# A change to a kernel

A Trainium2 kernel in raw Bass. Each change is traced through the code before it is run; then its result is given, and at the end why.

## The inputs

From the reference program:

~~~python
kernel_name = 'mk_conv_attn_hybrid_d2_conv_nchw128_r2_a4537f'
~~~

The reference program's inputs, by name, type and shape:

~~~text
x: float32 [4, 64, 32, 32]
L0_conv_ln1_w: float32 [64]
L0_conv_ln1_b: float32 [64]
L0_conv_qkv_w: float32 [192, 64]
L0_conv_proj_w: float32 [64, 64]
L0_conv_proj_b: float32 [64]
L0_conv_ln2_w: float32 [64]
L0_conv_ln2_b: float32 [64]
L0_conv_fc1_w: float32 [128, 64]
L0_conv_fc1_b: float32 [128]
L0_conv_fc2_w: float32 [64, 128]
L0_conv_fc2_b: float32 [64]
L1_attn_Wq: float32 [512, 64]
L1_attn_Wk: float32 [512, 64]
L1_attn_Wv: float32 [512, 64]
L1_attn_Wu: float32 [64, 512]
L1_attn_bu: float32 [64]
L1_ffn_W: float32 [64, 64]
L1_ffn_V: float32 [64, 64]
L1_ffn_gamma: float32 [64]
L1_ffn_beta: float32 [64]
~~~

## The kernel

This version passes the check below. Parts that the changes do not touch are left out, as marked.

~~~python
from contextlib import ExitStack
import concourse.bass as bass
from concourse import mybir
F32 = mybir.dt.float32
BF16 = mybir.dt.bfloat16
I32 = mybir.dt.int32
ALU = mybir.AluOpType
ACT = mybir.ActivationFunctionType
AX_X = mybir.AxisListType.X
P = 128
B, C, N = 4, 64, 1024
HALF = N // 2
H0 = 4
HD = C // H0
HP = P // H0
KT = N // P
PARTS = 3
RUNS = (((0, 2), (1, 1), (2, 0)), ((0, 1), (1, 0)), ((0, 0),))
TERMS = sum(len(r) for r in RUNS)
KQ = TERMS * HD
QT = KT // 2
ROWS = H0 * QT
PIECES = ROWS * 2
UNITS = KT * 2
H1 = 8
W = 32
TQ = 4
TG = HALF // TQ
NG = P // (H1 * TQ)
GU = TG // NG
GK = W + TQ
BLOCKS = HALF // W
BK = 2 * W
BQ = H1 * W
PAD = W - 1
XW = HALF + W
STAGES = 8
TOKS = 4
BPS = BLOCKS // STAGES
UPS = GU // STAGES
GSEL = 2
UPG = GU // GSEL
L = 16
CH = HALF // L
COLS = B * CH
WARM = 12
ALL_PASSES = 2 * CH
START_TOL = 2.0 ** -18
GRAM_LIMIT = 4.0
VECTORS = ["ln1_w", "ln1_b", "proj_b", "ln2_w", "ln2_b", "fc1_b", "fc2_b", "attn_b", "gamma", "beta"]
FIRST = {"mean_c": P, "vectors": len(VECTORS), "wq": P, "wk": P, "wv": P}
REST = {"ident": P, "mean_all": P, "shift_half": P, "den_select": P, "window_mask": 2 * UPS * GK, "block_mask": BPS * BQ,
        "block_ones": P, "part_scale": 4, "wproj": C, "wfc1": 2 * P, "wfc2": C, "w_in": P, "v_rec": P}
EARLY = {"w1q": H1 * C, "w1k": H1 * C, "w1v": H1 * C, "w1u": H1 * C, "unit_select": UPG * P}
def layernorm_stages(b, which):
    return [(n, b, which) for n in ("ln_mean", "ln_square", "ln_var", "ln_scale")]
def project_stages(b):
    return [*layernorm_stages(b, 1), ("project", b), ("split", b)]
def max_stages(b, half, units):
    pieces = [("max_piece", b, half, i) for i in range(PIECES)]
    per = -(-PIECES // (units - 1))
    out = [pieces[i * per:(i + 1) * per] for i in range(units - 1)]
    return out + [[("max_neg", b, half), ("max_rows", b, half), ("max_parts", b, half)]]
def mlp_stages(b):
    return [("den", b), ("den_exp", b), ("o_norm", b), ("proj", b), *layernorm_stages(b, 2), ("fc1", b), ("fc2", b)]
def window_stages(b):
    out = [("keys", b), ("round", b)]
    for h in range(H1):
        out.append(("queries", b, h))
        if h:
            out.append(("round_query", b, h - 1))
    out += [("tokens", b, 0), ("round_query", b, H1 - 1)] + [("tokens", b, r) for r in range(1, TOKS)]
    out += [("windows", b, r) for r in range(STAGES)]
    out += [("win_max", b), ("win_rows", b), ("win_parts", b), ("blk_scores", b, 0), ("blk_mask", b, 0)]
    for r in range(STAGES):
        if r + 1 < STAGES:
            out.append(("blk_scores", b, r + 1))
        out.append(("blk_den", b, r))
        if r + 1 < STAGES:
            out.append(("blk_mask", b, r + 1))
        out.append(("blk_out", b, r))
    return out + [("unify", b, h) for h in range(0, H1, 2)]
def rest_stages(b):
    return [*mlp_stages(b), *layernorm_stages(b, 3), *window_stages(b), *layernorm_stages(b, 4), ("wx", b)]
def attend_stages(b):
    out = []
    for half in range(2):
        if half == 0:
            ahead = max_stages(b, 1, KT)
        else:
            ahead = max_stages(b + 1, 0, KT) if b + 1 < B else [[] for _ in range(KT)]
        for j in range(KT):
            u = half * KT + j
            pieces = ahead[j]
            for h in range(H0):
                out += [("scores", b, u, h), *pieces[len(pieces) * h // H0:len(pieces) * (h + 1) // H0]]
            if u:
                out.append(("values", b, u - 1))
    return out + [("values", b, UNITS - 1)]
ROOM = {"ln_mean": 3.0, "ln_square": 2.0, "ln_var": 3.0, "ln_scale": 2.0, "den": 3.0, "den_exp": 2.0, "o_norm": 3.0,
        "proj": 2.0, "fc1": 3.0, "fc2": 3.0, "keys": 3.0, "round": 0.0, "round_query": 0.0, "queries": 1.0, "tokens": 1.0, "windows": 1.0,
        "win_max": 4.0, "win_rows": 3.0, "win_parts": 3.0, "blk_scores": 1.0, "blk_mask": 0.5, "blk_den": 1.0, "blk_out": 0.5,
        "unify": 0.25, "wx": 1.0}
def merged(main, other, room, start=0):
    out, done, total = [], 0, 0.0
    for i, x in enumerate(main):
        out.append(x)
        share = sum(room) * max(0, i + 1 - start) / (len(main) - start)
        while done < len(other) and total + room[done] <= share + 1e-6:
            total += room[done]
            out.append(other[done])
            done += 1
    return out + other[done:]
LAST_CUT = 2
def order_of_stages():
    out = [*project_stages(0), ("products",), *(x for unit in max_stages(0, 0, 2) for x in unit)]
    for b in range(B):
        main = attend_stages(b)
        first = project_stages(b + 1) if b + 1 < B else []
        other = rest_stages(b - 1) if b else []
        start = 3 * len(first)
        if first:
            main[:start] = [y for i, x in enumerate(main[:start]) for y in ([x, first[i // 3]] if i % 3 == 2 else [x])]
            start += len(first)
        if b + 1 == B:
            cut = other.index(("blk_scores", b - 1, LAST_CUT))
            end = other.index(("ln_mean", b - 1, 4))
            other, late, norm = other[:cut], other[cut:end], other[end:end + 4]
        out += merged(main, other, [ROOM.get(name, 1.0) for name, *_ in other], start)
    early = mlp_stages(B - 1)
    out += merged(late, early, [1.0] * len(early))
    for x, y in zip(norm, layernorm_stages(B - 1, 3)):
        out += [x, y]
    return out + [("wx", B - 2), *window_stages(B - 1), *layernorm_stages(B - 1, 4), ("wx", B - 1)]
def build(nc, a, out):
    with ExitStack() as ctx:
        def sb(name, shape, dt=F32):
            return ctx.enter_context(nc.sbuf_tensor(name, shape, dt))
        def sem(name):
            return ctx.enter_context(nc.semaphore(name))
# ... lines 141 to 155 left out
        unit_sel = sb("unit_sel", [PARTS * 2 * UPG, UPG, P], BF16)
        abd = sb("abd", [P, H1, P])
        gbd = sb("gbd", [P, H1, P])
        X = sb("X", [P, B, HALF])
# ... lines 160 to 171 left out
        QX = [x[0:KQ + PARTS, :, :, :] for x in QX_all]
        KX = [x[0:KQ + PARTS, :, :, :] for x in KX_all]
        VT = [sb(f"VT{i}", [P, KT, H0, HP]) for i in range(2)]
# ... lines 175 to 180 left out
        rlog = sb("rlog", [P, 2, HALF])
        probs = sb("probs", [P, 2, H0, HALF])
        o_sb = sb("o_sb", [P, 2, HALF])
        rden = sb("rden", [P, 2, HALF])
        rstep = sb("rstep", [P, 2, HALF])
# ... lines 186 to 188 left out
        x2s = [sb(f"x2_{i}", [P, HALF]) for i in range(2)]
# ... lines 190 to 195 left out
        xbd = sb("xbd", [P, XW, 2])
# ... lines 197 to 199 left out
        s_win = zs[:, TG * H1 * TQ // 2:].rearrange("p (s k) -> p s k", k=GK)
        y1 = zs[:, 0:H1 * TG * TQ].rearrange("p (h t q) -> p h t q", h=H1, q=TQ)
        x_tok = sb("x_tok", [P, BLOCKS, P])
        neg_m1 = sb("neg_m1", [P, GSEL, PARTS, 2 * UPG])
# ... lines 204 to 206 left out
        m1_part = sb("m1_part", [PARTS * 2 * UPG, GSEL, P], BF16)
        p1 = sb("p1", [P, 2, BPS * BQ])
        x3 = sb("x3", [P, B, HALF])
        wx = sb("wx", [P, L, B, CH])
        ys = probs[:, 0, :, :].rearrange("p a n -> p (a n)").rearrange("p (s b c) -> p s b c", s=L, b=B)
# ... lines 212 to 215 left out
        flag = sb("flag", [1, 2], I32)
        res = probs[:, 1, :, :]
        S = ctx.enter_context(nc.psum_tensor("S", [P, 2, 512], F32))
        O = ctx.enter_context(nc.psum_tensor("O", [P, 512], F32))
        R = ctx.enter_context(nc.psum_tensor("R", [P, 3, 512], F32))
        M = ctx.enter_context(nc.psum_tensor("M", [P, 2, 512], F32))
        scratch = nc.dram_tensor("qk_scratch", [B, 2, 2, PARTS, HD, H0, HALF], BF16, kind="Internal").ap()
        names = """x0_in first_in x_in rest_in early_in fills pool_fills ones_rows unit_sel_done abd_mm gbd_mm abd_done
# ... lines 224 to 227 left out
            fc1_mm gelu_done fc2_mm x2_done
            shift_mm xbd_a xbd_pad xbd_cast z_mm z_copied z_cast tok_mm tok_copied
            sw_mm sw_masked sw_max m1_rep m1_t m1_h m1_r m1_m m1_done
            s1_mm p1_exp p1_masked den1_mm den1_log rden1_done den1_prod rden1_new pv1_mm y1_done fin_mm x3_done
            wx_mm wx_copied bn_part bn_own bn_mm bn_mean bn_shift bn_sq bn_var bn_log bn_rstd bn_a bn_b bn_done
            gram_mm gram_sum gram_share ydiff_m pre_mm y_done ends_mm y0_moved y0_done ydiff_a ydiff_b
            dmax_t flag_a flag_b xpre_mm xy_done xends_mm xy0_done res_done out_done""".split()
        g = {n: sem(n) for n in names}
        def half_rows(h):
            return slice(h * C, (h + 1) * C)
        timeline = order_of_stages()
        lns = [a for name, *a in timeline if name == "ln_mean"]
        affine = [a for a in lns if a[1] in (1, 2)]
        def ln_no(b, which):
            return lns.index([b, which])
        def ln_in(b, which):
            return {1: X[:, b, :], 2: x1[:, :], 3: x2s[b % 2][:, :], 4: x3[:, b, :]}[which]
        def apart(b, which=2):
            return b == B - 1 and which in (2, 3)
        def ln_bufs(b, which):
            return last_ln if apart(b, which) else own_ln
        def ln_bank(b, which, i):
            return M[:, i, :] if apart(b, which) else R[:, i + (which == 4), :]
        def ln_dst(b, which):
            return ln_bufs(b, which)["ln_d"] if which < 3 or (b, which) == (B - 2, 4) else xh[:, :]
        def pair(b):
            return M[:, 0:2, :] if apart(b) else R[:, 0:2, :]
        def single(b):
            return S[:, 0, :] if apart(b) else R[:, 2, :]
        def recip_bufs(b):
            return (last_rlog, last_rden, last_rstep) if apart(b) else (rlog[:, :, :], rden[:, :, :], rstep[:, :, :])
        own_ln = {"ln_d": ln_d[:, :], "ln_q": ln_q[:, :], "ln_l": ln_l[:, :], "ln_r": ln_r[:, :]}
        def run(stages):
            for name, *args in timeline:
                if name in stages:
                    stages[name](*args)
        block = ctx.enter_context(nc.Block())
        @block.sync
        def _(sp):
            def load_x(b0, b1, signal):
                for half in range(2):
                    sp.dma_start(X[half_rows(half), b0:b1, :],
                                 a["x"][b0:b1, :, half * HALF:(half + 1) * HALF].rearrange("b c n -> c b n")).then_inc(g[signal], 16)
            load_x(0, 1, "x0_in")
            sp.dma_start(pack["first"][:], a["first"]).then_inc(g["first_in"], 16)
            sp.dma_start(pack["early"], a["early"]).then_inc(g["early_in"], 16)
            sp.dma_start(pack["rest"][:], a["rest"]).then_inc(g["rest_in"], 16)
            load_x(1, B, "x_in")
            def relayout(b):
                sp.wait_ge(g["qk_lo"], b + 1)
                for half in range(2):
                    sp.dma_start(scratch[b, half].rearrange("q r d h n -> (d h) (q r) n"),
                                 qk_rows[half_rows(half), :, :]).then_inc(g["qk_dram"], 16)
                sp.wait_ge(g["qk_dram"], 32 * (b + 1))
                if b >= 2:
                    sp.wait_ge(g["st_mm"], H0 * UNITS * (b - 1))
                row = 0
                for run_ in RUNS:
                    rows = len(run_) * HD
                    for q, dst in enumerate((QX[b % 2], KX[b % 2])):
                        p0 = run_[0][0] if q == 0 else PARTS - 1 - run_[0][1]
                        sp.dma_start(dst[row:row + rows, :, :, :].rearrange("p a h n -> p a (h n)"),
                                     scratch[b, :, q, p0:p0 + len(run_)].rearrange("a r d h n -> (r d) a (h n)")
                                     ).then_inc(g["qk_in"], 16)
                    row += rows
            def shift_rows(b, half):
                sp.wait_ge(g["mx_done"], 2 * b + half + 1)
                for p in range(PARTS):
                    sp.dma_start(QX[b % 2][KQ + p:KQ + p + 1, half, :, :].rearrange("o h (t n) -> o (h t) n", n=P),
                                 mx_part[p * ROWS:(p + 1) * ROWS, :]).then_inc(g["shift_in"], 16)
            run({"split": relayout, "max_parts": shift_rows})
            sp.wait_ge(g["res_done"], 1)
            for half in range(2):
                sp.dma_start(out[:, :, half * HALF:(half + 1) * HALF].rearrange("b c n -> c b n"),
                             res[half_rows(half), :, :]).then_inc(g["out_done"], 16)
            sp.wait_ge(g["out_done"], 32)
        @block.gpsimd
        def _(pool):
            nc.gpsimd.memset(eps[:], 1e-5).then_inc(g["pool_fills"], 1)
            for i in range(2):
                nc.gpsimd.memset(VT[i][:], 0.0).then_inc(g["pool_fills"], 1)
            pool.wait_ge(g["pool_fills"], 3)
            for i in range(2):
                nc.gpsimd.memset(VT[i][:, :, :, HD:HD + 1], 1.0).then_inc(g["pool_fills"], 1)
            nc.gpsimd.memset(xbd[:], 0.0)
            nc.gpsimd.memset(y0[:], 0.0).then_inc(g["pool_fills"], 1)
            for i in range(2):
                pool.wait_ge(g["pool_fills"], 6 + i)
                nc.gpsimd.memset(KX[i][KQ:KQ + PARTS, :, :, :], 1.0).then_inc(g["pool_fills"], 1)
        @block.tensor
        def _(pe):
            mm = nc.tensor.matmul
            def ln_mean(b, which):
# ... lines 321 to 324 left out
                    pe.wait_ge(g["x_in"], 32)
                elif which == 2:
                    pe.wait_ge(g["x1_done"], b + 1)
                elif which == 3:
                    pe.wait_ge(g["x2_done"], b + 1)
                elif which == 4:
                    pe.wait_ge(g["x3_done"], b + 1)
                mm(ln_bank(b, which, 0), t["mean_c"], ln_in(b, which), start=True, stop=True).then_inc(g["ln_mean"], 1)
            def ln_var(b, which):
                pe.wait_ge(g["ln_sq"], ln_no(b, which) + 1)
                mm(ln_bank(b, which, 1), t["mean_c"], ln_bufs(b, which)["ln_q"], start=True, stop=True).then_inc(g["ln_var"], 1)
            def project(b):
                pe.wait_ge(g["ln_out"], affine.index([b, 1]) + 1)
                mm(R[:, 0, :], t["wq"], x_ln[:], start=True, stop=True)
                mm(R[:, 1, :], t["wk"], x_ln[:], start=True, stop=True).then_inc(g["qk_mm"], 1)
# ... lines 340 to 344 left out
            def max_piece(b, half, i):
# ... lines 346 to 349 left out
                if i == 0:
                    pe.wait_ge(g["qk_in"], 16 * 2 * len(RUNS) * (b + 1))
                    if hn:
                        pe.wait_ge(g["mx_r"], hn)
# ... lines 354 to 357 left out
            def max_rows(b, half):
                pe.wait_ge(g["negmax"], 2 * b + half + 1)
                mm(M[0:PARTS * ROWS, 0, 0:P], neg_max[:], t["ident"], start=True, stop=True).then_inc(g["negmax_t"], 1)
# ... lines 361 to 392 left out
            def proj(b):
                pe.wait_ge(g["o_normed"], b + 1)
                if b + 2 < B:
                    pe.wait_ge(g["v_copied"], b + 3)
                for half in range(2):
                    last = mm(single(b)[half_rows(half), :], t["wproj"], o_norm[:, half, :], start=True, stop=True)
                last.then_inc(g["proj_mm"], 1)
            def fc1(b):
                pe.wait_ge(g["ln_out"], affine.index([b, 2]) + 1)
                for half in range(2):
                    last = mm(pair(b)[:, half, :], t["wfc1"][:, half, :], x_ln[:], start=True, stop=True)
                last.then_inc(g["fc1_mm"], 1)
            def fc2(b):
                pe.wait_ge(g["gelu_done"], b + 1)
                for half in range(2):
                    last = mm(single(b)[half_rows(half), :], t["wfc2"], hid[:, half, :], start=True, stop=True)
                last.then_inc(g["fc2_mm"], 1)
            def keys(b):
                pe.wait_ge(g["ln_norm"], ln_no(b, 3) + 1)
                mm(R[:, 2, 0:PAD], t["shift_half"], xh[:, HALF - PAD:HALF], start=True, stop=True).then_inc(g["shift_mm"], 1)
# ... lines 413 to 420 left out
            def tokens(b, r):
# ... lines 422 to 430 left out
                last.then_inc(g["tok_mm"], 1)
            def windows(b, r):
                if r == 0:
                    pe.wait_ge(g["unit_sel_done"], 1)
# ... lines 435 to 438 left out
                else:
                    pe.wait_ge(g["sw_masked"], b * STAGES + r - 2)
                for k in range(UPS):
                    for gi in range(NG):
# ... lines 443 to 445 left out
                last.then_inc(g["sw_mm"], 1)
            def win_rows(b):
                pe.wait_ge(g["m1_rep"], b + 1)
                for gs in range(GSEL):
                    last = mm(R[0:PARTS * 2 * UPG, 2, gs * P:(gs + 1) * P], neg_m1[:, gs, :, :], t["ident"], start=True, stop=True)
                last.then_inc(g["m1_t"], 1)
            def blk_scores(b, r):
                n = b * STAGES + r
                if r == 0:
                    pe.wait_ge(g["m1_done"], b + 1)
                else:
                    pe.wait_ge(g["p1_exp"], n)
                for k in range(BPS):
                    i = r * BPS + k
                    mm(R[:, 0, k * BQ:(k + 1) * BQ], xbd[:, i * W:i * W + BK, :].rearrange("p k a -> p (k a)"),
                       z[:, i * 8:(i + 1) * 8, :, :], start=True, stop=False)
                    for uu in range(2):
                        u = 2 * i + uu
                        last = mm(R[:, 0, k * BQ + uu * P:k * BQ + (uu + 1) * P], unit_sel[:, u % UPG, :], m1_part[:, u // UPG, :],
                                  start=False, stop=(uu == 1))
                last.then_inc(g["s1_mm"], 1)
            def blk_den(b, r):
                n = b * STAGES + r
                pe.wait_ge(g["p1_masked"], n + 1)
                if n:
                    pe.wait_ge(g["den1_prod"], n)
                mm(R[:, 1, :], t["block_ones"], p1[:, r % 2, :], start=True, stop=True).then_inc(g["den1_mm"], 1)
                if n:
                    pe.wait_ge(g["y1_done"], n)
                for k in range(BPS):
                    last = mm(R[:, 2, k * BQ:(k + 1) * BQ], x_tok[:, r * BPS + k, :], p1[:, r % 2, k * BQ:(k + 1) * BQ],
                              start=True, stop=True)
                last.then_inc(g["pv1_mm"], 1)
            def unify(b, h0):
                if h0 == 0:
                    pe.wait_ge(g["y1_done"], (b + 1) * STAGES)
                for h in range(h0, h0 + 2):
                    last = mm(R[:, 0, :], gbd[:, h, :], y1[:, h, :, :], start=(h == 0), stop=(h == H1 - 1))
                if h0 + 2 == H1:
                    last.then_inc(g["fin_mm"], 1)
            def wx_(b):
                pe.wait_ge(g["ln_norm"], ln_no(b, 4) + 1)
                mm(R[:, 0, :], t["w_in"], ln_dst(b, 4), start=True, stop=True).then_inc(g["wx_mm"], 1)
            def products():
# ... lines 490 to 512 left out
            pe.wait_ge(g["bn_done"], 1)
            def rnn_step(step, prev, wait_prev, signal):
                bank = M[:, step % 2, 0:COLS]
                mm(bank, t["ident"], wx[:, step].rearrange("p b c -> p (b c)"), start=True, stop=False)
                wait_prev()
                mm(bank, t["v_rec"], prev.rearrange("p b c -> p (b c)"), start=False, stop=True).then_inc(signal, 1)
            mm(R[:, 2, 0:P], t["v_rec"], t["v_rec"], start=True, stop=True).then_inc(g["gram_mm"], 1)
            for ps, first in enumerate((L - WARM, 0)):
                for step in range(first, L):
                    n = ps * WARM + step - first
                    def wait_prev(step=step, n=n, first=first, ps=ps):
                        if step > first:
                            pe.wait_ge(g["y_done"], n)
                        elif ps:
                            pe.wait_ge(g["y0_done"], 1)
                    if n >= 2:
                        pe.wait_ge(g["y_done"], n - 1)
                    rnn_step(step, ys[:, step - 1] if step > first else y0[:], wait_prev, g["pre_mm"])
                pe.wait_ge(g["y_done"], n + 1)
# ... lines 532 to 541 left out
                        def wait_prev(step=step):
                            if step:
                                pe.wait_ge(g["xy_done"], i * L + step)
# ... lines 545 to 549 left out
        def _(act):
            A = nc.scalar.activation
            def ln_square(b, which):
                act.wait_ge(g["ln_ctr"], ln_no(b, which) + 1)
                A(ln_bufs(b, which)["ln_q"], ln_bufs(b, which)["ln_d"], ACT.Square).then_inc(g["ln_sq"], 1)
            def ln_var(b, which):
                i = ln_no(b, which)
                act.wait_ge(g["ln_var"], i + 1)
                A(ln_bufs(b, which)["ln_l"], ln_bank(b, which, 1), ACT.Ln, bias=eps[:, 0:1]).then_inc(g["ln_log"], 1)
                act.wait_ge(g["ln_log"], i + 1)
                A(ln_bufs(b, which)["ln_r"], ln_bufs(b, which)["ln_l"], ACT.Exp, scale=-0.5).then_inc(g["ln_rstd"], 1)
            def project(b):
                act.wait_ge(g["qk_mm"], b + 1)
# ... lines 563 to 572 left out
            def scores(b, u, h):
                n = b * UNITS + u
                if n >= 2 and h == 0:
                    act.wait_ge(g["pv_mm"], n - 1)
                act.wait_ge(g["st_mm"], H0 * n + h + 1)
                A(probs[:, u % 2, h, :], S[:, (H0 * n + h) % 2, :], ACT.Exp, scale=HD ** -0.5).then_inc(g["exp_done"], 1)
            def den(b):
                act.wait_ge(g["den_mm"], b + 1)
                A(recip_bufs(b)[0], pair(b), ACT.Ln).then_inc(g["den_log"], 1)
            def den_exp(b):
                act.wait_ge(g["den_log"], b + 1)
                A(recip_bufs(b)[1], recip_bufs(b)[0], ACT.Exp, scale=-1.0).then_inc(g["rden_done"], 1)
            def fc1(b):
                act.wait_ge(g["fc1_mm"], b + 1)
                A(hid[:, :, :], pair(b), ACT.Gelu, bias=v["fc1_b"]).then_inc(g["gelu_done"], 1)
                nc.scalar.preload_act_table_set("natural_log_exp_and_others")
            def queries(b, h):
                act.wait_ge(g["z_mm"], b * H1 + h + 1)
                A(z[:, :, h, :], R[:, h % 3, :].rearrange("p (t q) -> p t q", q=TQ), ACT.Copy).then_inc(g["z_copied"], 1)
            def blk_scores(b, r):
                n = b * STAGES + r
                act.wait_ge(g["s1_mm"], n + 1)
                if n >= 2:
                    act.wait_ge(g["pv1_mm"], n - 1)
                A(p1[:, r % 2, :], R[:, 0, :], ACT.Exp).then_inc(g["p1_exp"], 1)
            def blk_den(b, r):
                n = b * STAGES + r
                act.wait_ge(g["den1_mm"], n + 1)
                if n >= 2:
                    act.wait_ge(g["y1_done"], n - 1)
                A(rlog[:, r % 2, :], R[:, 1, :], ACT.Ln).then_inc(g["den1_log"], 1)
                act.wait_ge(g["den1_log"], n + 1)
                A(rden[:, r % 2, :], rlog[:, r % 2, :], ACT.Exp, scale=-1.0).then_inc(g["rden1_done"], 1)
            def wx_(b):
                act.wait_ge(g["wx_mm"], b + 1)
                A(wx[:, :, b, :], R[:, 0, :].rearrange("p (c s) -> p s c", s=L), ACT.Copy).then_inc(g["wx_copied"], 1)
            def products():
# ... lines 610 to 624 left out
            act.wait_ge(g["bn_var"], 1)
            A(stat[:, 7:8], stat[:, 6:7], ACT.Ln, bias=eps[:, 0:1]).then_inc(g["bn_log"], 1)
            act.wait_ge(g["bn_log"], 1)
            A(stat[:, 8:9], stat[:, 7:8], ACT.Exp, scale=-0.5).then_inc(g["bn_rstd"], 1)
            nc.scalar.preload_act_table(ACT.Sigmoid)
            for n, step in enumerate([*range(L - WARM, L), *range(L)]):
                act.wait_ge(g["pre_mm"], n + 1)
                A(ys[:, step].rearrange("p b c -> p (b c)"), M[:, step % 2, 0:COLS], ACT.Sigmoid).then_inc(g["y_done"], 1)
            act.wait_ge(g["flag_b"], 1)
            moved = act.value_load(flag[0:1, 0:1])
            with act.If(moved):
                with act.Fori(0, ALL_PASSES) as i:
                    for step in range(L):
                        act.wait_ge(g["xpre_mm"], i * L + step + 1)
                        A(ys[:, step].rearrange("p b c -> p (b c)"), M[:, step % 2, 0:COLS], ACT.Sigmoid).then_inc(g["xy_done"], 1)
        @block.vector
        def _(dve):
            TT, TS, STT = nc.vector.tensor_tensor, nc.vector.tensor_scalar, nc.vector.scalar_tensor_tensor
            def products():
                dve.wait_ge(g["early_in"], 16)
                dve.wait_ge(g["rest_in"], 16)
                nc.vector.tensor_copy(unit_sel[:], t["unit_select"]).then_inc(g["unit_sel_done"], 1)
            def ln_mean(b, which):
                if which == 1 and b == 1:
                    dve.wait_ge(g["x_in"], 32)
                dve.wait_ge(g["ln_mean"], ln_no(b, which) + 1)
                TT(ln_bufs(b, which)["ln_d"], ln_in(b, which), ln_bank(b, which, 0), ALU.subtract).then_inc(g["ln_ctr"], 1)
# ... lines 652 to 658 left out
            def project(b):
                dve.wait_ge(g["qk_hi"], b + 1)
                if b:
                    dve.wait_ge(g["qk_lo"], b)
                TT(qk_rest[:, :, :], R[:, 0:2, :], hi_rows, ALU.subtract).then_inc(g["qk_rst"], 1)
            def split(b):
                dve.wait_ge(g["qk_rst"], b + 1)
                nc.vector.tensor_copy(mid_rows, qk_rest[:, :, :]).then_inc(g["qk_mid"], 1)
                dve.wait_ge(g["qk_mid"], b + 1)
                TT(qk_rows[:, 2, :], qk_rest[:, 0, :], mid_rows[:, 0, :], ALU.subtract)
                TT(qk_rows[:, 3, :], qk_rest[:, 1, :], mid_rows[:, 1, :], ALU.subtract).then_inc(g["qk_lo"], 1)
            def max_piece(b, half, i):
                row, kh = divmod(i, 2)
                n = (2 * b + half) * PIECES + i
                dve.wait_ge(g["max_mm"], n + 1)
                nc.vector.tensor_reduce(part_max[:, row, kh:kh + 1], M[:, n % 2, :], AX_X, ALU.max).then_inc(g["max_red"], 1)
            def max_neg(b, half):
                dve.wait_ge(g["max_red"], (2 * b + half + 1) * PIECES)
                for p in range(PARTS):
                    last = nc.vector.tensor_reduce(neg_max[:, p, :], part_max[:, :, :], AX_X, ALU.max, negate=True)
                last.then_inc(g["negmax"], 1)
# ... lines 680 to 694 left out
            def values(b, u):
# ... lines 696 to 699 left out
                if b:
                    dve.wait_ge(g["o_normed"], b)
                nc.vector.tensor_copy(o_sb[:, half, :], O[:]).then_inc(g["o_copied"], 1)
            def o_norm_(b):
                dve.wait_ge(g["rden_done"], b + 1)
                _, first, step = recip_bufs(b)
                TT(step, pair(b), first, ALU.mult).then_inc(g["den_prod"], 1)
                dve.wait_ge(g["den_prod"], b + 1)
                STT(step, step, 2.0, first, ALU.subtract, ALU.mult, reverse0=True).then_inc(g["rden_new"], 1)
                dve.wait_ge(g["rden_new"], b + 1)
                TT(o_norm[:], o_sb[:], step, ALU.mult).then_inc(g["o_normed"], 1)
            def proj(b):
                dve.wait_ge(g["proj_mm"], b + 1)
                STT(x1[:], single(b), v["proj_b"], X[:, b, :], ALU.add, ALU.add).then_inc(g["x1_done"], 1)
            def fc2(b):
                dve.wait_ge(g["fc2_mm"], b + 1)
                STT(x2s[b % 2][:], single(b), v["fc2_b"], x1[:], ALU.add, ALU.add).then_inc(g["x2_done"], 1)
            def keys(b):
                dve.wait_ge(g["ln_norm"], ln_no(b, 3) + 1)
                if b:
                    dve.wait_ge(g["s1_mm"], STAGES * b)
                nc.vector.tensor_copy(xbd[0:C, PAD:PAD + HALF, 0], xh[0:C, :])
                nc.vector.tensor_copy(xbd[C:P, PAD:PAD + HALF, 1], xh[C:P, :]).then_inc(g["xbd_a"], 1)
                dve.wait_ge(g["shift_mm"], b + 1)
                nc.vector.tensor_copy(xbd[C:P, 0:PAD, 1], R[C:P, 2, 0:PAD]).then_inc(g["xbd_pad"], 1)
            def round_keys(b):
                dve.wait_ge(g["xbd_a"], b + 1)
                dve.wait_ge(g["xbd_pad"], b + 1)
                nc.vector.tensor_copy(xbd16[:], xbd[:].rearrange("p k a -> p a k")).then_inc(g["xbd_cast"], 1)
            def round_query(b, h):
                dve.wait_ge(g["z_copied"], b * H1 + h + 1)
                if b and h == 0:
                    dve.wait_ge(g["fin_mm"], b)
                nc.vector.tensor_copy(z16[:, :, h, :], z[:, :, h, :]).then_inc(g["z_cast"], 1)
            def tokens(b, r):
                n = BLOCKS // TOKS
                dve.wait_ge(g["tok_mm"], b * TOKS + r + 1)
                nc.vector.tensor_copy(x_tok[:, r * n:(r + 1) * n, :],
                                      R[:, (2 + r) % 3, :].rearrange("p (k m) -> p k m", m=P)).then_inc(g["tok_copied"], 1)
            def windows(b, r):
                dve.wait_ge(g["sw_mm"], b * STAGES + r + 1)
                TT(s_win[:, r * UPS * 2:(r + 1) * UPS * 2, :], R[:, r % 3, 0:UPS * 2 * GK].rearrange("p (s k) -> p s k", k=GK),
                   t["window_mask"].rearrange("p (s k) -> p s k", k=GK), ALU.add).then_inc(g["sw_masked"], 1)
            def win_max(b):
                dve.wait_ge(g["sw_masked"], (b + 1) * STAGES)
                nc.vector.tensor_reduce(neg_m1[:, :, 0, :], s_win.rearrange("p (g s) k -> p g s k", g=GSEL), AX_X, ALU.max,
                                        negate=True).then_inc(g["sw_max"], 1)
                dve.wait_ge(g["sw_max"], b + 1)
                nc.vector.tensor_copy(neg_m1[:, :, 1, :], neg_m1[:, :, 0, :])
                nc.vector.tensor_copy(neg_m1[:, :, 2, :], neg_m1[:, :, 0, :]).then_inc(g["m1_rep"], 1)
            rows1 = slice(0, PARTS * 2 * UPG)
            def win_rows(b):
                dve.wait_ge(g["m1_t"], b + 1)
                ps = R[rows1, 2, 0:GSEL * P].rearrange("p (g n) -> p g n", g=GSEL)
                nc.vector.tensor_copy(m1_hi[:], ps).then_inc(g["m1_h"], 1)
                dve.wait_ge(g["m1_h"], b + 1)
                STT(m1_rest[:], m1_hi[:], t["part_scale"][rows1, 0:1], ps, ALU.mult, ALU.add).then_inc(g["m1_r"], 1)
            def win_parts(b):
                dve.wait_ge(g["m1_r"], b + 1)
                nc.vector.tensor_copy(m1_mid[:], m1_rest[:]).then_inc(g["m1_m"], 1)
                dve.wait_ge(g["m1_m"], b + 1)
                STT(m1_part[:], m1_mid[:], t["part_scale"][rows1, 1:2], m1_rest[:], ALU.mult, ALU.add).then_inc(g["m1_done"], 1)
            def blk_mask(b, r):
                dve.wait_ge(g["p1_exp"], b * STAGES + r + 1)
                TT(p1[:, r % 2, :], p1[:, r % 2, :], t["block_mask"], ALU.min).then_inc(g["p1_masked"], 1)
            def blk_out(b, r):
                n = b * STAGES + r
                dve.wait_ge(g["rden1_done"], n + 1)
                TT(rstep[:, r % 2, :], R[:, 1, :], rden[:, r % 2, :], ALU.mult).then_inc(g["den1_prod"], 1)
                dve.wait_ge(g["den1_prod"], n + 1)
                STT(rstep[:, r % 2, :], rstep[:, r % 2, :], 2.0, rden[:, r % 2, :], ALU.subtract, ALU.mult,
                    reverse0=True).then_inc(g["rden1_new"], 1)
                dve.wait_ge(g["pv1_mm"], n + 1)
                dve.wait_ge(g["rden1_new"], n + 1)
                k = TG // STAGES
                TT(y1[:, :, r * k:(r + 1) * k, :].rearrange("p h t q -> p t h q"),
                   R[:, 2, :].rearrange("p (t h q) -> p t h q", h=H1, q=TQ),
                   rstep[:, r % 2, :].rearrange("p (t h q) -> p t h q", h=H1, q=TQ), ALU.mult).then_inc(g["y1_done"], 1)
            def wx_part(b):
                dve.wait_ge(g["wx_copied"], b + 1)
                nc.vector.bn_stats(bn_parts[:, b, :], wx[:, :, b, :]).then_inc(g["bn_part"], 1)
            def unify(b, h0):
                if h0 + 2 < H1:
                    return
                dve.wait_ge(g["fin_mm"], b + 1)
                STT(x3[:, b, :], R[:, 0, :], v["attn_b"], x2s[b % 2][:], ALU.add, ALU.add).then_inc(g["x3_done"], 1)
            nc.vector.memset(abd[:], 0.0).then_inc(g["fills"], 1)
            nc.vector.memset(gbd[:], 0.0).then_inc(g["fills"], 1)
            dve.wait_ge(g["x0_in"], 32)
            dve.wait_ge(g["first_in"], 16)
            run({"products": products, "ln_mean": ln_mean, "ln_scale": ln_scale, "project": project, "split": split,
                 "o_norm": o_norm_, "round": round_keys, "wx": wx_part, "max_piece": max_piece, "max_neg": max_neg,
# ... lines 792 to 794 left out
            dve.wait_ge(g["bn_part"], B)
            nc.vector.bn_aggr(stat[:, 0:2], bn_parts[:]).then_inc(g["bn_own"], 1)
            dve.wait_ge(g["bn_mm"], 1)
            TT(stat[:, 3:4], R[:, 0, 0:1], stat[:, 0:1], ALU.subtract).then_inc(g["bn_shift"], 1)
            TS(stat[:, 5:6], R[:, 0, 0:1], -1.0, None, ALU.mult).then_inc(g["bn_mean"], 1)
            dve.wait_ge(g["bn_shift"], 1)
            TT(stat[:, 4:5], stat[:, 3:4], stat[:, 3:4], ALU.mult).then_inc(g["bn_sq"], 1)
            dve.wait_ge(g["bn_sq"], 1)
            TT(stat[:, 6:7], R[:, 0, 1:2], stat[:, 4:5], ALU.add).then_inc(g["bn_var"], 1)
            dve.wait_ge(g["bn_rstd"], 1)
            TT(stat[:, 9:10], stat[:, 8:9], v["gamma"], ALU.mult).then_inc(g["bn_a"], 1)
            dve.wait_ge(g["bn_a"], 1)
            STT(stat[:, 10:11], stat[:, 5:6], stat[:, 9:10], v["beta"], ALU.mult, ALU.add).then_inc(g["bn_b"], 1)
            dve.wait_ge(g["bn_b"], 1)
            flat = wx[:].rearrange("p s b c -> p (s b c)")
            TS(flat, flat, stat[:, 9:10], stat[:, 10:11], ALU.mult, ALU.add).then_inc(g["bn_done"], 1)
            def new_starts(dst, ends, last_sem):
                nc.vector.tensor_copy(dst[:, :, 1:CH], ys[:, L - 1, :, 0:CH - 1])
                nc.vector.tensor_copy(dst[:, :, 0], R[:, 0, 0:B]).then_inc(last_sem, 1)
            dve.wait_ge(g["gram_mm"], 1)
            nc.vector.tensor_reduce(stat[:, 11:12], R[:, 2, 0:P], AX_X, ALU.add, apply_absolute_value=True).then_inc(g["gram_sum"], 1)
            dve.wait_ge(g["gram_sum"], 1)
            TS(stat[:, 14:15], stat[:, 11:12], 1.0 / GRAM_LIMIT, None, ALU.mult).then_inc(g["gram_share"], 1)
            dve.wait_ge(g["ends_mm"], 1)
            new_starts(y0, None, g["y0_done"])
            dve.wait_ge(g["ends_mm"], 2)
            new_starts(y0n, None, g["y0_moved"])
            dve.wait_ge(g["y0_moved"], 1)
            TT(ydiff[:], y0n[:], y0[:], ALU.subtract).then_inc(g["ydiff_a"], 1)
            dve.wait_ge(g["ydiff_a"], 1)
            nc.vector.tensor_reduce(stat[:, 15:16], ydiff[:].rearrange("p b c -> p (b c)"), AX_X, ALU.max,
                                    apply_absolute_value=True).then_inc(g["ydiff_m"], 1)
            dve.wait_ge(g["ydiff_m"], 1)
            STT(stat[:, 12:13], stat[:, 15:16], 1.0 / START_TOL, stat[:, 14:15], ALU.mult, ALU.max).then_inc(g["ydiff_b"], 1)
            dve.wait_ge(g["dmax_t"], 1)
            nc.vector.tensor_reduce(stat[0:1, 13:14], R[0:1, 1, 0:P], AX_X, ALU.max).then_inc(g["flag_a"], 1)
            dve.wait_ge(g["flag_a"], 1)
            TS(flag[0:1, 0:1], stat[0:1, 13:14], 1.0, None, ALU.is_gt)
            nc.vector.tensor_copy(y0[:], y0n[:]).then_inc(g["flag_b"], 1)
            dve.wait_ge(g["flag_b"], 1)
            moved = dve.value_load(flag[0:1, 0:1])
            with dve.If(moved):
                with dve.Fori(0, ALL_PASSES) as i:
                    dve.wait_ge(g["xends_mm"], i + 1)
                    new_starts(y0, None, g["xy0_done"])
            TT(res[:].rearrange("p b (c s) -> p b c s", s=L), ys[:].rearrange("p s b c -> p b c s"),
               x3[:].rearrange("p b (c s) -> p b c s", s=L), ALU.add).then_inc(g["res_done"], 1)
def kernel(**inputs):
    import numpy as np
    import concourse.bacc as bacc
    from concourse.bass_utils import run_bass_kernel_spmd
    f = np.float32
    g = {k: np.asarray(x) for k, x in inputs.items()}
    def both(m):
        o = np.zeros((2 * m.shape[0], 2 * m.shape[1]), m.dtype)
        o[:m.shape[0], :m.shape[1]] = m
        o[m.shape[0]:, m.shape[1]:] = m
        return o
    def twice(x):
        return np.concatenate([x, x])
# ... lines 855 to 862 left out
    arr["window_mask"] = np.tile(np.where(ok, 0.0, -1e30).astype(f), (1, 2 * UPS))
# ... lines 864 to 866 left out
    arr["block_mask"] = np.tile(np.where(ok, 1e30, 0.0).astype(f), (1, BPS))
    row = np.arange(PARTS * 2 * UPG)
    unit, half = row % (2 * UPG) // 2, row % 2
# ... lines 870 to 882 left out
    for half in range(2):
# ... lines 884 to 886 left out
    def padded(m):
        return np.concatenate([m, np.zeros_like(m)])
# ... lines 889 to 901 left out
        at = 0
# ... lines 903 to 905 left out
    for n in arrays:
        aps[n] = nc.dram_tensor(n, arrays[n].shape, mybir.dt.from_np(arrays[n].dtype), kind="ExternalInput").ap()
    out = nc.dram_tensor("result", (B, C, N), F32, kind="ExternalOutput").ap()
# ... lines 909 to 912 left out
~~~

## The check

Each version is built for the chip and then run in the instruction-level simulator with its race detector on. The run must end, and the outputs must be finite and agree with the reference within bounds. A version can fail by a data race, a semaphore race, a deadlock, NaN or inf, wrong values, a read of memory that it has not written, or a refusal by the build. The simulator fills memory that was never written with NaN and refuses most reads of bytes that still belong to an earlier tile. The race detector takes semaphore waits and drains, with what follows from them, as order. Queue order serves between TensorE's matmuls and transposes, except in the row-tile case below; on another engine it does not order a compute instruction's write after an earlier compute instruction's read, whatever the distance. It also counts as data races, when nothing orders them, two engines on one PSUM bank and 32-partition quadrant, reads included; two matmuls from different row tiles of one tiling mode into one bank and quadrant; and two Pool instructions in which different Q7 cores both read or both write the same 16 partitions, the cores being counted from each operand's start partition. A wait on an engine's compute instruction covers its earlier compute instructions. Most reads of SBUF or PSUM bytes last written under another tensor's name are refused, padding included.

## Change 1, to the kernel above

~~~diff
--- before.py
+++ after.py
@@ -38,6 +38,7 @@
 TOKS = 4
 BPS = BLOCKS // STAGES
 UPS = GU // STAGES
+RC = HALF // STAGES
 GSEL = 2
 UPG = GU // GSEL
 L = 16
@@ -63,6 +64,19 @@
     return out + [[("max_neg", b, half), ("max_rows", b, half), ("max_parts", b, half)]]
 def mlp_stages(b):
     return [("den", b), ("den_exp", b), ("o_norm", b), ("proj", b), *layernorm_stages(b, 2), ("fc1", b), ("fc2", b)]
+def merged(main, other, room, start=0):
+    out, done, total = [], 0, 0.0
+    for i, x in enumerate(main):
+        out.append(x)
+        share = sum(room) * max(0, i + 1 - start) / (len(main) - start)
+        while done < len(other) and total + room[done] <= share + 1e-6:
+            total += room[done]
+            out.append(other[done])
+            done += 1
+    return out + other[done:]
+UNIFY_CUT = 4
+def unify_parts(b):
+    return 2 if b == B - 1 else 1
 def window_stages(b):
     out = [("keys", b), ("round", b)]
     for h in range(H1):
@@ -70,8 +84,11 @@
         if h:
             out.append(("round_query", b, h - 1))
     out += [("tokens", b, 0), ("round_query", b, H1 - 1)] + [("tokens", b, r) for r in range(1, TOKS)]
-    out += [("windows", b, r) for r in range(STAGES)]
-    out += [("win_max", b), ("win_rows", b), ("win_parts", b), ("blk_scores", b, 0), ("blk_mask", b, 0)]
+    for r in range(STAGES):
+        out.append(("windows", b, r))
+        if r == STAGES // GSEL:
+            out.append(("win_max", b, 0))
+    out += [("win_max", b, 1), ("win_rows", b), ("win_parts", b), ("blk_scores", b, 0), ("blk_mask", b, 0)]
     for r in range(STAGES):
         if r + 1 < STAGES:
             out.append(("blk_scores", b, r + 1))
@@ -79,7 +96,11 @@
         if r + 1 < STAGES:
             out.append(("blk_mask", b, r + 1))
         out.append(("blk_out", b, r))
-    return out + [("unify", b, h) for h in range(0, H1, 2)]
+    unify = [[("unify", b, h, i) for h in range(0, H1, 2)] for i in range(unify_parts(b))]
+    if len(unify) > 1:
+        at = out.index(("blk_out", b, UNIFY_CUT)) + 1
+        out[at:] = merged(out[at:], unify[0], [1.0] * len(unify[0]))
+    return out + unify[-1]
 def rest_stages(b):
     return [*mlp_stages(b), *layernorm_stages(b, 3), *window_stages(b), *layernorm_stages(b, 4), ("wx", b)]
 def attend_stages(b):
@@ -101,16 +122,6 @@
         "proj": 2.0, "fc1": 3.0, "fc2": 3.0, "keys": 3.0, "round": 0.0, "round_query": 0.0, "queries": 1.0, "tokens": 1.0, "windows": 1.0,
         "win_max": 4.0, "win_rows": 3.0, "win_parts": 3.0, "blk_scores": 1.0, "blk_mask": 0.5, "blk_den": 1.0, "blk_out": 0.5,
         "unify": 0.25, "wx": 1.0}
-def merged(main, other, room, start=0):
-    out, done, total = [], 0, 0.0
-    for i, x in enumerate(main):
-        out.append(x)
-        share = sum(room) * max(0, i + 1 - start) / (len(main) - start)
-        while done < len(other) and total + room[done] <= share + 1e-6:
-            total += room[done]
-            out.append(other[done])
-            done += 1
-    return out + other[done:]
 LAST_CUT = 2
 def order_of_stages():
     out = [*project_stages(0), ("products",), *(x for unit in max_stages(0, 0, 2) for x in unit)]
@@ -231,7 +242,7 @@
             s1_mm p1_exp p1_masked den1_mm den1_log rden1_done den1_prod rden1_new pv1_mm y1_done fin_mm x3_done
             wx_mm wx_copied bn_part bn_own bn_mm bn_mean bn_shift bn_sq bn_var bn_log bn_rstd bn_a bn_b bn_done
             gram_mm gram_sum gram_share ydiff_m pre_mm y_done ends_mm y0_moved y0_done ydiff_a ydiff_b
-            dmax_t flag_a flag_b xpre_mm xy_done xends_mm xy0_done res_done out_done""".split()
+            dmax_t flag_a flag_b xpre_mm xy_done xends_mm xy0_done res_done xres_done out_done""".split()
         g = {n: sem(n) for n in names}
         def half_rows(h):
             return slice(h * C, (h + 1) * C)
@@ -256,6 +267,14 @@
             return S[:, 0, :] if apart(b) else R[:, 2, :]
         def recip_bufs(b):
             return (last_rlog, last_rden, last_rstep) if apart(b) else (rlog[:, :, :], rden[:, :, :], rstep[:, :, :])
+        def unify_rounds(b, i):
+            return (0, STAGES) if unify_parts(b) == 1 else ((0, UNIFY_CUT), (UNIFY_CUT, STAGES))[i]
+        def s1_bank(b, r):
+            return S[:, r % 2, :] if b == B - 1 else R[:, 0, :]
+        def den1_bank(b, r):
+            return M[:, r % 2, :] if b == B - 1 else R[:, 1, :]
+        def pv1_bank(b, r):
+            return R[:, 1 + r % 2, :] if b == B - 1 else R[:, 2, :]
         own_ln = {"ln_d": ln_d[:, :], "ln_q": ln_q[:, :], "ln_l": ln_l[:, :], "ln_r": ln_r[:, :]}
         def run(stages):
             for name, *args in timeline:
@@ -296,11 +315,19 @@
                     sp.dma_start(QX[b % 2][KQ + p:KQ + p + 1, half, :, :].rearrange("o h (t n) -> o (h t) n", n=P),
                                  mx_part[p * ROWS:(p + 1) * ROWS, :]).then_inc(g["shift_in"], 16)
             run({"split": relayout, "max_parts": shift_rows})
+            def store():
+                for half in range(2):
+                    sp.dma_start(out[:, :, half * HALF:(half + 1) * HALF].rearrange("b c n -> c b n"),
+                                 res[half_rows(half), :, :]).then_inc(g["out_done"], 16)
             sp.wait_ge(g["res_done"], 1)
-            for half in range(2):
-                sp.dma_start(out[:, :, half * HALF:(half + 1) * HALF].rearrange("b c n -> c b n"),
-                             res[half_rows(half), :, :]).then_inc(g["out_done"], 16)
+            store()
             sp.wait_ge(g["out_done"], 32)
+            sp.wait_ge(g["flag_b"], 1)
+            moved = sp.value_load(flag[0:1, 0:1])
+            with sp.If(moved):
+                sp.wait_ge(g["xres_done"], 1)
+                store()
+                sp.wait_ge(g["out_done"], 64)
         @block.gpsimd
         def _(pool):
             nc.gpsimd.memset(eps[:], 1e-5).then_inc(g["pool_fills"], 1)
@@ -328,7 +355,7 @@
                 elif which == 3:
                     pe.wait_ge(g["x2_done"], b + 1)
                 elif which == 4:
-                    pe.wait_ge(g["x3_done"], b + 1)
+                    pe.wait_ge(g["x3_done"], b + unify_parts(b))
                 mm(ln_bank(b, which, 0), t["mean_c"], ln_in(b, which), start=True, stop=True).then_inc(g["ln_mean"], 1)
             def ln_var(b, which):
                 pe.wait_ge(g["ln_sq"], ln_no(b, which) + 1)
@@ -453,34 +480,39 @@
                 n = b * STAGES + r
                 if r == 0:
                     pe.wait_ge(g["m1_done"], b + 1)
-                else:
+                elif b + 1 < B:
                     pe.wait_ge(g["p1_exp"], n)
+                elif r >= 2:
+                    pe.wait_ge(g["p1_exp"], n - 1)
                 for k in range(BPS):
                     i = r * BPS + k
-                    mm(R[:, 0, k * BQ:(k + 1) * BQ], xbd[:, i * W:i * W + BK, :].rearrange("p k a -> p (k a)"),
+                    mm(s1_bank(b, r)[:, k * BQ:(k + 1) * BQ], xbd[:, i * W:i * W + BK, :].rearrange("p k a -> p (k a)"),
                        z[:, i * 8:(i + 1) * 8, :, :], start=True, stop=False)
                     for uu in range(2):
                         u = 2 * i + uu
-                        last = mm(R[:, 0, k * BQ + uu * P:k * BQ + (uu + 1) * P], unit_sel[:, u % UPG, :], m1_part[:, u // UPG, :],
+                        last = mm(s1_bank(b, r)[:, k * BQ + uu * P:k * BQ + (uu + 1) * P], unit_sel[:, u % UPG, :], m1_part[:, u // UPG, :],
                                   start=False, stop=(uu == 1))
                 last.then_inc(g["s1_mm"], 1)
             def blk_den(b, r):
                 n = b * STAGES + r
                 pe.wait_ge(g["p1_masked"], n + 1)
-                if n:
-                    pe.wait_ge(g["den1_prod"], n)
-                mm(R[:, 1, :], t["block_ones"], p1[:, r % 2, :], start=True, stop=True).then_inc(g["den1_mm"], 1)
-                if n:
-                    pe.wait_ge(g["y1_done"], n)
+                free = n if b + 1 < B else n - 1 if r >= 2 else 0
+                if free:
+                    pe.wait_ge(g["den1_prod"], free)
+                mm(den1_bank(b, r), t["block_ones"], p1[:, r % 2, :], start=True, stop=True).then_inc(g["den1_mm"], 1)
+                if free:
+                    pe.wait_ge(g["y1_done"], free)
                 for k in range(BPS):
-                    last = mm(R[:, 2, k * BQ:(k + 1) * BQ], x_tok[:, r * BPS + k, :], p1[:, r % 2, k * BQ:(k + 1) * BQ],
+                    last = mm(pv1_bank(b, r)[:, k * BQ:(k + 1) * BQ], x_tok[:, r * BPS + k, :], p1[:, r % 2, k * BQ:(k + 1) * BQ],
                               start=True, stop=True)
                 last.then_inc(g["pv1_mm"], 1)
-            def unify(b, h0):
+            def unify(b, h0, i):
+                r0, r1 = unify_rounds(b, i)
                 if h0 == 0:
-                    pe.wait_ge(g["y1_done"], (b + 1) * STAGES)
+                    pe.wait_ge(g["y1_done"], b * STAGES + r1)
                 for h in range(h0, h0 + 2):
-                    last = mm(R[:, 0, :], gbd[:, h, :], y1[:, h, :, :], start=(h == 0), stop=(h == H1 - 1))
+                    last = mm(R[:, 0, r0 * RC:r1 * RC], gbd[:, h, :], y1[:, h, r0 * RC // TQ:r1 * RC // TQ, :],
+                              start=(h == 0), stop=(h == H1 - 1))
                 if h0 + 2 == H1:
                     last.then_inc(g["fin_mm"], 1)
             def wx_(b):
@@ -594,13 +626,13 @@
                 act.wait_ge(g["s1_mm"], n + 1)
                 if n >= 2:
                     act.wait_ge(g["pv1_mm"], n - 1)
-                A(p1[:, r % 2, :], R[:, 0, :], ACT.Exp).then_inc(g["p1_exp"], 1)
+                A(p1[:, r % 2, :], s1_bank(b, r), ACT.Exp).then_inc(g["p1_exp"], 1)
             def blk_den(b, r):
                 n = b * STAGES + r
                 act.wait_ge(g["den1_mm"], n + 1)
                 if n >= 2:
                     act.wait_ge(g["y1_done"], n - 1)
-                A(rlog[:, r % 2, :], R[:, 1, :], ACT.Ln).then_inc(g["den1_log"], 1)
+                A(rlog[:, r % 2, :], den1_bank(b, r), ACT.Ln).then_inc(g["den1_log"], 1)
                 act.wait_ge(g["den1_log"], n + 1)
                 A(rden[:, r % 2, :], rlog[:, r % 2, :], ACT.Exp, scale=-1.0).then_inc(g["rden1_done"], 1)
             def wx_(b):
@@ -740,11 +772,13 @@
                 dve.wait_ge(g["sw_mm"], b * STAGES + r + 1)
                 TT(s_win[:, r * UPS * 2:(r + 1) * UPS * 2, :], R[:, r % 3, 0:UPS * 2 * GK].rearrange("p (s k) -> p s k", k=GK),
                    t["window_mask"].rearrange("p (s k) -> p s k", k=GK), ALU.add).then_inc(g["sw_masked"], 1)
-            def win_max(b):
-                dve.wait_ge(g["sw_masked"], (b + 1) * STAGES)
-                nc.vector.tensor_reduce(neg_m1[:, :, 0, :], s_win.rearrange("p (g s) k -> p g s k", g=GSEL), AX_X, ALU.max,
+            def win_max(b, gs):
+                dve.wait_ge(g["sw_masked"], b * STAGES + (gs + 1) * STAGES // GSEL)
+                nc.vector.tensor_reduce(neg_m1[:, gs, 0, :], s_win.rearrange("p (g s) k -> p g s k", g=GSEL)[:, gs], AX_X, ALU.max,
                                         negate=True).then_inc(g["sw_max"], 1)
-                dve.wait_ge(g["sw_max"], b + 1)
+                if gs + 1 < GSEL:
+                    return
+                dve.wait_ge(g["sw_max"], GSEL * (b + 1))
                 nc.vector.tensor_copy(neg_m1[:, :, 1, :], neg_m1[:, :, 0, :])
                 nc.vector.tensor_copy(neg_m1[:, :, 2, :], neg_m1[:, :, 0, :]).then_inc(g["m1_rep"], 1)
             rows1 = slice(0, PARTS * 2 * UPG)
@@ -765,7 +799,7 @@
             def blk_out(b, r):
                 n = b * STAGES + r
                 dve.wait_ge(g["rden1_done"], n + 1)
-                TT(rstep[:, r % 2, :], R[:, 1, :], rden[:, r % 2, :], ALU.mult).then_inc(g["den1_prod"], 1)
+                TT(rstep[:, r % 2, :], den1_bank(b, r), rden[:, r % 2, :], ALU.mult).then_inc(g["den1_prod"], 1)
                 dve.wait_ge(g["den1_prod"], n + 1)
                 STT(rstep[:, r % 2, :], rstep[:, r % 2, :], 2.0, rden[:, r % 2, :], ALU.subtract, ALU.mult,
                     reverse0=True).then_inc(g["rden1_new"], 1)
@@ -773,16 +807,18 @@
                 dve.wait_ge(g["rden1_new"], n + 1)
                 k = TG // STAGES
                 TT(y1[:, :, r * k:(r + 1) * k, :].rearrange("p h t q -> p t h q"),
-                   R[:, 2, :].rearrange("p (t h q) -> p t h q", h=H1, q=TQ),
+                   pv1_bank(b, r).rearrange("p (t h q) -> p t h q", h=H1, q=TQ),
                    rstep[:, r % 2, :].rearrange("p (t h q) -> p t h q", h=H1, q=TQ), ALU.mult).then_inc(g["y1_done"], 1)
             def wx_part(b):
                 dve.wait_ge(g["wx_copied"], b + 1)
                 nc.vector.bn_stats(bn_parts[:, b, :], wx[:, :, b, :]).then_inc(g["bn_part"], 1)
-            def unify(b, h0):
+            def unify(b, h0, i):
                 if h0 + 2 < H1:
                     return
-                dve.wait_ge(g["fin_mm"], b + 1)
-                STT(x3[:, b, :], R[:, 0, :], v["attn_b"], x2s[b % 2][:], ALU.add, ALU.add).then_inc(g["x3_done"], 1)
+                r0, r1 = unify_rounds(b, i)
+                dve.wait_ge(g["fin_mm"], b + 1 + i)
+                STT(x3[:, b, r0 * RC:r1 * RC], R[:, 0, r0 * RC:r1 * RC], v["attn_b"], x2s[b % 2][:, r0 * RC:r1 * RC],
+                    ALU.add, ALU.add).then_inc(g["x3_done"], 1)
             nc.vector.memset(abd[:], 0.0).then_inc(g["fills"], 1)
             nc.vector.memset(gbd[:], 0.0).then_inc(g["fills"], 1)
             dve.wait_ge(g["x0_in"], 32)
@@ -808,6 +844,9 @@
             dve.wait_ge(g["bn_b"], 1)
             flat = wx[:].rearrange("p s b c -> p (s b c)")
             TS(flat, flat, stat[:, 9:10], stat[:, 10:11], ALU.mult, ALU.add).then_inc(g["bn_done"], 1)
+            def result(step):
+                return TT(res[:].rearrange("p b (c s) -> p b c s", s=L)[:, :, :, step], ys[:, step],
+                          x3[:].rearrange("p b (c s) -> p b c s", s=L)[:, :, :, step], ALU.add)
             def new_starts(dst, ends, last_sem):
                 nc.vector.tensor_copy(dst[:, :, 1:CH], ys[:, L - 1, :, 0:CH - 1])
                 nc.vector.tensor_copy(dst[:, :, 0], R[:, 0, 0:B]).then_inc(last_sem, 1)
@@ -817,6 +856,10 @@
             TS(stat[:, 14:15], stat[:, 11:12], 1.0 / GRAM_LIMIT, None, ALU.mult).then_inc(g["gram_share"], 1)
             dve.wait_ge(g["ends_mm"], 1)
             new_starts(y0, None, g["y0_done"])
+            for step in range(L):
+                dve.wait_ge(g["y_done"], WARM + step + 1)
+                last = result(step)
+            last.then_inc(g["res_done"], 1)
             dve.wait_ge(g["ends_mm"], 2)
             new_starts(y0n, None, g["y0_moved"])
             dve.wait_ge(g["y0_moved"], 1)
@@ -837,8 +880,10 @@
                 with dve.Fori(0, ALL_PASSES) as i:
                     dve.wait_ge(g["xends_mm"], i + 1)
                     new_starts(y0, None, g["xy0_done"])
-            TT(res[:].rearrange("p b (c s) -> p b c s", s=L), ys[:].rearrange("p s b c -> p b c s"),
-               x3[:].rearrange("p b (c s) -> p b c s", s=L), ALU.add).then_inc(g["res_done"], 1)
+                dve.wait_ge(g["out_done"], 32)
+                for step in range(L):
+                    last = result(step)
+                last.then_inc(g["xres_done"], 1)
 def kernel(**inputs):
     import numpy as np
     import concourse.bacc as bacc
~~~

### Trace

1. Hunks in order.
- `RC = HALF // STAGES` = 64; `merged` moved up; `UNIFY_CUT = 4`; `unify_parts` is 2 for b = 3 only.
- `win_max` split by `gs`; part 0 follows `windows` r = 4.
- `unify` gains `i`; for b = 3 part 0 is merged in after `blk_out` 4.
- New semaphore `xres_done`; b = 3 uses `S[r%2]` (scores), `M[r%2]` (den), `R[1+r%2]` (pv).
- SP: `store()` after `res_done`, again under `If(moved)`.
- PE: new waits on `x3_done`, `p1_exp`, `den1_prod`, `y1_done`; `unify` writes `R[:, 0, r0*64:r1*64]`.
- ACT: reads moved to the new banks.
- DVE: split reduce, new banks, split `x3` write, per-step `result`.

2. Stage order for b = 3 after `blk_out` 4 (sc = blk_scores, den, mask, out). Main: sc6 den5 mask6 out5 sc7 den6 mask7 out6 den7 out7, ten items. Share after item i is 0.4(i+1), so the four part-0 items enter after i = 2, 4, 7, 9. Result: sc6 den5 mask6 U0 out5 sc7 U2 den6 mask7 out6 U4 den7 out7 U6, then part 1 with h = 0, 2, 4, 6. `order_of_stages` indexes only b = 2 stages, which keep their names.

3. `win_max`: TG = 128, NG = 4, GU = 32, UPS = 4, so each `windows` stage writes 8 rows of `s_win`, 64 in all. Group 0 is rows 0..31, stages 0..3; the wait `b*8 + 4` matches. Group 1 waits for `b*8 + 8`. `sw_max` rises twice per batch, and the copies wait for `2(b+1)`. Both groups are written before the copies read them.

4. Scores bank `S[r%2]`, b = 3, n = 24 + r. Is the bank free at r = 0, 1? Earlier users include the attention exps and `single(3)` = `S[:, 0, :]`, last read by DVE `fc2`, which increments `x2_done`; PE waits `x2_done >= 4` in `ln_mean(3, 3)`. The exps of batch 3 precede ACT's `ln_var(3, 3)`, on which the `ln_norm` wait in PE `keys(3)` rests through `ln_scale` (partly left out). For r >= 2 the reader is the exp of r-2, which brings `p1_exp` to n-1; the wait is `n - 1`. The exp waits `s1_mm >= n+1`. The accumulation groups stay sequential inside a bank, as before the change in `R[:, 0]`, each opened by `start=True` over its own 256 columns.

5. Den bank `M[r%2]`. First use: `M` was last read by `ln_mean`/`ln_var` of (3, 3), upstream of `ln_norm` that `keys(3)` waits for. For r >= 2: `free = n - 1`, the product of r-2, which itself waited `rden1_done`, so ACT's Ln read is covered. ACT Ln and DVE product on one bank are ordered by `rden1_done >= n+1`. Does ACT's Ln of r+1 meet DVE's read of r? They are in different banks.

6. PV bank `R[1+r%2]`. First use at r = 0, 1: earlier readers include DVE `keys` (bank 2), `tokens`, `windows`, `win_rows` (bank 2) and ACT `queries`. PE waited `m1_done >= 4` at sc0, an increment of DVE `win_parts`, which covers the earlier DVE reads; `round_query` waited `z_copied` before that, covering ACT. For r >= 2 `y1_done >= n-1` covers the reader of r-2. DVE reads after `pv1_mm >= n+1`. `p1`, `rlog`, `rden` waits on ACT are index-based and still name r-2. `rstep[r%2]` is rewritten by the product of r+2 after `rden1_done`, whose ACT stage waited `y1_done >= n-1`; ordered.

7. `unify` part 0: r0, r1 = 0, 4; columns 0..255 of `R[:, 0]`; `y1` tokens 0..63, written by `blk_out` 0..3 (k = 16 each). Wait `y1_done >= 28`. Later `y1` writes touch tokens 80 and above, disjoint from these reads. For b = 3 no other matmul writes bank 0 between U0 and U6, so the group is not broken. Bank 0's earlier readers (`windows`, `tokens` and ACT `queries` among them, with ACT `wx_(2)` before `queries`) are covered as in step 6. U6 brings `fin_mm` from 3 to 4.

8. Part 0 evacuation against part 1. DVE: `dve.wait_ge(g["fin_mm"], b + 1 + i)` = 4, then the STT reads `R[:, 0, 0:256]` on all 128 partitions. PE, directly after U6 in its stream: `unify(3, 0, 1)` waits only `y1_done >= b*STAGES + r1` = 32, then writes `R[:, 0, 256:512]`. Does that wait cover the STT? `y1_done` reaches 32 at out7, which precedes U6 in the DVE stream, so it covers instructions before out7 and not the later STT. The STT increments `x3_done` to 4; PE's next wait on it is `x3_done >= 5` in `ln_mean(3, 4)`, after all of part 1. In the other direction the STT waits for `fin_mm` 4, while part 1's last matmul gives 5. `R` is `[P, 3, 512]` fp32, so `R[:, 0, :]` is one 2 KiB bank. The Trainium skill, "PSUM — Partial Sum Buffer", states that two engines on one bank and quadrant collide even at disjoint columns. Eight PE writes and one DVE read of bank 0 have no order either way: a PSUM bank conflict, present on every schedule.

9. Counts afterwards: DVE part 1 waits `fin_mm >= 5` and brings `x3_done` to 5; `b + unify_parts(b)` gives 1, 2, 3, 5. No wait is unreachable. PE den7 needs mask7, DVE out7 needs den7, U6 follows; no cycle.

10. `result(step)`: the second pass's sigmoid for `step` brings `y_done` to WARM + step + 1, the value waited. `res` is `probs[:, 1]` and `ys` is `probs[:, 0]`, same tensor name, disjoint. Output shape [P, 4, 32] with step 16 matches `ys[:, step]`; all operands are SBUF from partition 0. PE's second pass needs only `y0_done`, incremented before the loop. The last instruction's `res_done` covers the earlier fifteen. The `x3` read follows `x3_done` through `ln_mean`, `wx`, `bn_part`.

11. SP tail: `flag_b` is incremented by the copy after the flag write, which covers it. Under `If(moved)`, ACT rewrites `ys` after `flag_b`, later on DVE than the `result` reads; DVE rewrites `res` after `out_done >= 32`; the second store follows `xres_done`. PE's `xends_mm` line is left out, and `xends_mm` is not judged.

12. Weighing: steps 3 to 7 and 9 to 11 close on printed waits. Step 8 does not: PE's part-1 matmuls into `R[:, 0, 256:512]` and DVE's read of `R[:, 0, 0:256]` share bank and quadrants with no wait linking them. The build has no new illegal operand, and nothing earlier in the run fails. The forecast is a data race reported at the last batch's `unify`.

Verdict before the run: it fails with a data race (chance of passing: 4 in 100).

### Result

The version failed with a data race.

~~~text
PsumBankConflict: PSUM bank conflict (core 0): PE WRITE(R) and the earlier DVE READ(R) both use PSUM bank 3, partitions 0-31, and nothing orders them: the earlier instruction is DVE instruction #660 and engine PE is only synchronized with DVE instructions through #659.
Prior Instruction I-5706 : DVE TensorScalarPtr wait:S[fin_mm]>=4 out=[dt.float32@x3_set+1536:[[2048, 128], [1, 256]]] in=[dt.float32@R_set:[[1536, 128], [1, 256]], dt.float32@s_first_set+135:[[522, 128], [1, 1]], dt.float32@x2_1_set:[[512, 128], [1, 256]]] op0=AluOpType.add reverse0=False op1=AluOpType.add reverse1=False apply_transpose=False is_tensor_scalar_addr=False is_scalar_tensor_tensor=True is_tensor_tensor_scan=False negate_second_output=False  update:S[x3_done]++1
Current Instruction I-2908 :  PE Matmult wait:S[y1_done]>=32 out=[dt.float32@R_set+256:[[1536, 128], [1, 256]]] in=[dt.float32@zs_set+256:[[4352, 128], [1, 256]], dt.float32@gbd_set:[[1024, 128], [1, 128]]] start_tensor_calc=True stop_tensor_calc=False tile_size=(128, 128) tile_position=(0, 0) 
~~~

## Trying a fix

Step 8 found this fault: I-5706, DVE #660, reads `R[:, 0, 0:256]` after `fin_mm` 4, while I-2908 writes from `R_set+256` after only `y1_done` 32, covering #659. PE needs that read's own increment, `x3_done` 4, before part 1.

~~~diff
--- before.py
+++ after.py
@@ -511,4 +511,6 @@
                 if h0 == 0:
                     pe.wait_ge(g["y1_done"], b * STAGES + r1)
+                    if i:
+                        pe.wait_ge(g["x3_done"], b + i)
                 for h in range(h0, h0 + 2):
                     last = mm(R[:, 0, r0 * RC:r1 * RC], gbd[:, h, :], y1[:, h, r0 * RC // TQ:r1 * RC // TQ, :],
~~~

For b = 3 and i = 1 the new wait is `x3_done >= 4`, reached exactly by the part 0 STT, whose own `fin_mm >= 4` follows U6 on PE, so no cycle arises. Later part 1 matmuls inherit the order by queue. No count changes. The remaining risk is a second fault in the reworked output tail or in left-out lines, which the first race would have hidden; the printed waits there appear closed. Chance of passing: 88 in 100.

The patched version passed the check.

The run confirms that `x3_done >= b + i`, which is 4 for the last batch, orders part 1's matmuls after part 0's evacuation, and that no further fault shows; the patched version was not run on a chip. The patch cures the fault with one wait. It gives up the overlap of part 1's matmuls with that evacuation and keeps the early part 0 matmuls and everything else in the change.

## Why change 1 failed

The rule is one engine at a time per PSUM bank and quadrant, whatever the columns, as the Trainium skill, "PSUM — Partial Sum Buffer", states. Before the change `unify` was one group: the DVE read followed its last matmul, and PE's `x3_done` wait stood before its next write of the bank.

A chip can be harmed too: both instructions are ready once part 0's last matmul and `blk_out(3, 7)` have finished, so overlap is likely, and the skill page reports `PSUM_COLLISION` and wrong read data even at disjoint columns (not run).

The trace in hindsight. Step 8 decided it, on the stage order of step 2, which recounts correctly.

Step 10 is false in "PE's second pass needs only `y0_done`": it also waits on `y_done`, which ACT increments, so no cycle with DVE's `result` loop follows.

Step 7 is off in "tokens 80 and above": `y1_done >= 28` covers the last batch's `blk_out` 0..3 only, so the writes it leaves open begin with `blk_out(3, 4)` at 64..79. These are still disjoint from part 0's reads of 0..63.

Steps 4 and 5 rested on the left-out `ln_scale` for the first use of `S` and `M`, and step 11 left `xends_mm` unjudged. The patched version keeps all of those lines and passes, so the checker found no fault in what the run executed. For the `xends_mm` lines under `If(moved)` this says something only if the run took that branch, and the output shown does not tell.

To carry over. When one matmul group is split by columns into parts that are evacuated separately, check whether the parts share a 2 KiB PSUM bank and a 32-partition quadrant, and whether the next part's first matmul is ordered after the previous part's evacuation, for example by a wait on the semaphore that it or a later compute instruction of its engine increments, or by a chain of waits that follows from it; disjoint columns do not separate the engines.
